# A third edge-weight buffer and a re-pipelined prologue and attention phase in the two-layer graph kernel

A Trainium2 kernel in raw Bass, reviewed for correctness before it was run.

## The reference

~~~python
import numpy as np
import jax
import jax.numpy as jnp
def _softmax(x, axis=-1):
    return jax.nn.softmax(x, axis=axis)
def _gelu(x):
    return jax.nn.gelu(x, approximate=True)
def _silu(x):
    return jax.nn.silu(x)
def _sigmoid(x):
    return jax.nn.sigmoid(x)
def _layernorm(x, axis=-1, eps=1e-05):
    m = jnp.mean(x, axis=axis, keepdims=True)
    v = jnp.var(x, axis=axis, keepdims=True)
    return (x - m) / jnp.sqrt(v + eps)
def _scatter_add(tgt, idx, src, axis=0):
    return tgt.at[idx].add(src)
def _segment_sum(src, seg, n):
    return jax.ops.segment_sum(src, seg, n)
kernel_name = 'mk_adj_preln_d2_adj_r2_3a23d5'
def setup_inputs(seed: int=0):
    np.random.seed(seed)
    _w = jnp.asarray
    def _rec_inputs():
        import jax
        import jax.numpy as jnp
        _gk = jax.random.key(seed)
        x = -0.000929 + 1 * jax.random.normal(jax.random.fold_in(_gk, 1), (4096, 128), jnp.float32)
        _a = jax.random.bernoulli(jax.random.fold_in(_gk, 2), 0.00390625, (4096, 4096))
        _a = jnp.logical_or(_a, jnp.eye(4096, dtype=bool))
        _af = _a.astype(jnp.float32)
        adj = _af
        return (x, adj)
    x, adj = _rec_inputs()
    def _L0_gnn_setup():
        import jax, jax.numpy as jnp
        import numpy as np
        N, DIN, DOUT = (4096, 128, 128)
        NEG = -9000000000000000.0
        ALPHA = 0.2
        key = jax.random.key(seed)
        kx, ka, kw, ks, kr = jax.random.split(key, 5)
        X = jax.random.normal(kx, (N, DIN), dtype=jnp.float32)
        A = (jax.random.uniform(ka, (N, N)) < 0.01).astype(jnp.float32)
        A = A.at[jnp.arange(N), jnp.arange(N)].set(1.0)
        lim_w = float(np.sqrt(6.0 / (DIN + DOUT)))
        W = jax.random.uniform(kw, (DOUT, DIN), jnp.float32, -lim_w, lim_w)
        b = jnp.zeros((DOUT,), jnp.float32)
        lim_a = float(np.sqrt(6.0 / (DOUT + 1)))
        a_s = jax.random.uniform(ks, (DOUT, 1), jnp.float32, -lim_a, lim_a)
        a_r = jax.random.uniform(kr, (DOUT, 1), jnp.float32, -lim_a, lim_a)
        return {'X': X, 'A': A, 'W': W, 'b': b, 'a_s': a_s, 'a_r': a_r}
    _L0_gnn_all = _L0_gnn_setup()
    _L0_gnn_in = {k: v for k, v in _L0_gnn_all.items() if k in ('W', 'b', 'a_s', 'a_r')}
    del _L0_gnn_all
    def _L1_gnn_setup():
        import jax, jax.numpy as jnp
        import numpy as np
        N, D = (4096, 128)
        EDGE_PROB = 0.005
        COS_EPS = 1e-08
        key = jax.random.key(seed)
        kx, ka = jax.random.split(key)
        x = jax.random.normal(kx, (N, D), dtype=jnp.float32)
        adj = (jax.random.uniform(ka, (N, N)) < EDGE_PROB).astype(jnp.float32)
        return {'t': jnp.float32(0.0), 'x': x, 'adj': adj, 'alpha': jnp.float32(0.5), 'beta': jnp.float32(1.0)}
    _L1_gnn_all = _L1_gnn_setup()
    _L1_gnn_in = {k: v for k, v in _L1_gnn_all.items() if k in ('t', 'alpha', 'beta')}
    del _L1_gnn_all
    return {'x': x, 'adj': adj, 'L0_gnn_W': _L0_gnn_in['W'], 'L0_gnn_b': _L0_gnn_in['b'], 'L0_gnn_a_s': _L0_gnn_in['a_s'], 'L0_gnn_a_r': _L0_gnn_in['a_r'], 'L1_gnn_t': _L1_gnn_in['t'], 'L1_gnn_alpha': _L1_gnn_in['alpha'], 'L1_gnn_beta': _L1_gnn_in['beta']}
def reference(x, adj, L0_gnn_W, L0_gnn_b, L0_gnn_a_s, L0_gnn_a_r, L1_gnn_t, L1_gnn_alpha, L1_gnn_beta):
    import jax
    import jax.numpy as jnp
    def _L0_gnn_ref(X, A, W, b, a_s, a_r):
        import jax, jax.numpy as jnp
        import numpy as np
        N, DIN, DOUT = (4096, 128, 128)
        NEG = -9000000000000000.0
        ALPHA = 0.2
        H = X @ W.T + b
        s = H @ a_s
        r = H @ a_r
        e = jax.nn.leaky_relu(A * s + A * r.T, negative_slope=ALPHA)
        masked = jnp.where(A > 0, e, NEG)
        att = jax.nn.softmax(masked, axis=1)
        H_out = att @ H
        return H_out
    def _L1_gnn_ref(t, x, adj, alpha, beta):
        import jax, jax.numpy as jnp
        import numpy as np
        N, D = (4096, 128)
        EDGE_PROB = 0.005
        COS_EPS = 1e-08
        deg = jnp.clip(adj.sum(axis=1), 1.0)
        dis = deg ** (-0.5)
        adj_norm = dis[:, None] * adj * dis[None, :]
        diffusion = adj_norm @ x - x
        norms = jnp.maximum(jnp.linalg.norm(x, axis=-1), COS_EPS)
        sim = x @ x.T / (norms[:, None] * norms[None, :])
        attn = jax.nn.softmax(beta * sim * adj, axis=1)
        attn = jax.lax.stop_gradient(attn)
        return diffusion + jax.nn.sigmoid(alpha) * (attn @ x - x)
    h = jnp.maximum(_layernorm(x, axis=-1), 0.0)
    x = x + _L0_gnn_ref(h, adj, L0_gnn_W, L0_gnn_b, L0_gnn_a_s, L0_gnn_a_r)
    h = jnp.maximum(_layernorm(x, axis=-1), 0.0)
    x = x + _L1_gnn_ref(L1_gnn_t, h, adj, L1_gnn_alpha, L1_gnn_beta)
    return x
_drawn_inputs = setup_inputs
def setup_inputs(seed=0):
    import zlib
    import numpy as np
    out = dict(_drawn_inputs(seed))
    spreads = {'L0_gnn_b': (0.0, 0.1)}
    factors = {}
    for name, (base, spread) in spreads.items():
        noise = np.random.default_rng([zlib.crc32(name.encode()), seed]).standard_normal(out[name].shape)
        drawn = base * np.exp(spread * noise) if base else spread * noise
        out[name] = jnp.asarray(drawn.astype(out[name].dtype))
    for name, factor in factors.items():
        out[name] = (out[name] * factor).astype(out[name].dtype)
    return out
~~~

## The kernel before

This version passed the check below.

Parts that the change does not touch are left out, as marked.

~~~python
from contextlib import ExitStack
import concourse.bass as bass
from concourse import mybir
ALU = mybir.AluOpType
ACT = mybir.ActivationFunctionType
F32 = mybir.dt.float32
F16 = mybir.dt.float16
BF16 = mybir.dt.bfloat16
U8 = mybir.dt.uint8
U16 = mybir.dt.uint16
AX = mybir.AxisListType
P = 128
SLOPE = 0.2
LN_EPS = 1e-5
COS_EPS = 1e-8
HN_SCALE = 256.0
DH_SCALE = 1024.0
H_SCALE = 64.0
EDGE = 4.0
Y_SCALE = 16.0
def gat_then_cosine_diffusion(nc, x, adjT, WT, params, out):
    N, D = x.shape
    T = N // P
    CW = 1024
    C = N // CW
    R = CW // P
    HW = CW // 2
    RH = R // 2
    A = D + 1
    BK = 3
    NT = C * T
    SLOTS = 4
    ASLOTS = 4
    TP = T // 2
# ... lines 35 to 38 left out
    BANKS = [(k, min(BK, R - BK * k)) for k in range((R + BK - 1) // BK)]
    def wait(engine, semaphore, value):
        if not (isinstance(value, int) and value <= 0):
            engine.wait_ge(semaphore, value)
    with ExitStack() as ctx:
        def sb(name, shape, dt=F32):
            return ctx.enter_context(nc.sbuf_tensor(name, shape, dt))
        def sem(name):
            return ctx.enter_context(nc.semaphore(name))
# ... lines 48 to 69 left out
        disd = sb("disd", [P, T])
        vj = sb("vj", [P, T])
        gj = sb("gj", [P, T])
        rden = sb("rden", [P, R])
        sc = sb("sc", [P, 16])
        (C_RMAX, C_RTOP, C_M8R, C_M2R, C_MBS, C_BAS, C_EMA, C_SIG, C_MSIG,
         C_BSC, C_NB, C_E0, C_AS, C_T) = range(14)
        def col(k):
            return sc[:, k:k + 1]
        def row(ap, t):
            return ap[:, bass.ds(t, 1), :].squeeze(1)
        def flat(ap):
            return ap.rearrange("p a b -> p (a b)")
        SHIFT = 16
        cb = cbuf[:, SHIFT:SHIFT + N]
        h1 = cbuf[:, SHIFT:SHIFT + N].rearrange("p (t d) -> p t d", d=D)
        hp = cbuf[:, :].bitcast(F16)[:, 0:T * (2 * D + 1)].rearrange("p (t a) -> p t a", a=2 * D + 1)
        late = flat(adj8[:, NT - T:NT, :]).bitcast(F32)
        h0 = late[:, 0:T * D].rearrange("p (t d) -> p t d", d=D)
        h0T = late[:, T * D:2 * T * D]
        wk = flat(adj8[:, NT - T - 4:NT - T, :]).bitcast(F32)
        par_sb = wk[:, 0:4 * P + 4]
        w_sb, as_sb, bc_sb = wk[:, 0:P], wk[:, P:2 * P], wk[:, 2 * P:3 * P]
        ar_as = wk[:, 3 * P:3 * P + 2]
        alpha, beta = wk[:, 3 * P + 2:3 * P + 3], wk[:, 3 * P + 3:3 * P + 4]
        brow = wk[:, 3 * P + 4:4 * P + 5]
        wtr = wk[:, 4 * P + 8:4 * P + 8 + A]
        ws_sb = wk[:, 6 * P:7 * P]
        adj_pairs = flat(adj8[:, :, :]).bitcast(U16).rearrange("p (n i) -> p n i", i=HW)
        dh = flat(stage[:, :, :]).bitcast(F16).rearrange("p (t k d) -> p t k d", k=2, d=D)
        yp = flat(stage[:, 0:2, :]).bitcast(F16).rearrange("p (b k i) -> p b k i", b=2, k=2)
        fin = flat(stage[:, 2:4, :])[:, 0:R * A].rearrange("p (r a) -> p r a", a=A)
        hnT = flat(gbuf[:, :, :])[:, 0:N].bitcast(F16).rearrange("p (k i) -> p k i", k=2)
        hn = flat(degs[:, :, :]).bitcast(F32).rearrange("p (t d) -> p t d", d=D)
        tot = degb[:, :].bitcast(F32)[:, 0:A]
        a16 = wt[:, 0, :].bitcast(BF16).rearrange("p (s i) -> p s i", s=ASLOTS)
        hparts = wt[:, 1, :].bitcast(F16).rearrange("p (k t d) -> p k t d", k=2, d=D)
        ps = ctx.enter_context(nc.psum_tensor("ps", [P, 8, 512], F32))
        def area(k):
            return flat(ps[:, 2 * k:2 * k + 2, :])
        def first_bank(c):
            return 4 * (c % 2)
        def acc(fb, r, width):
            b, o = bank(r)
            return ps[:, fb + b, o:o + width]
        def accs(fb, k, n):
            return ps[:, fb + k, 0:n * A].rearrange("p (r a) -> p r a", a=A)
        x_loaded = [sem(f"x_loaded{q}") for q in range(C)]
        w_loaded = sem("w_loaded")
        stage_loaded = [sem(f"stage_loaded{s}") for s in range(SLOTS)]
        adj_kept = sem("adj_kept")
        consts_ready = sem("consts_ready")
        pow_asked = sem("pow_asked")
        pow_done = sem("pow_done")
        dve_step = sem("dve_step")
        wprod_ready = sem("wprod_ready")
        wprod_kept = sem("wprod_kept")
        nmr_ready = sem("nmr_ready")
        h0_ready = [sem(f"h0_ready{q}") for q in range(C)]
        h0T_psum = sem("h0T_psum")
        h0T_ready = sem("h0T_ready")
        H_psum = sem("H_psum")
        H_kept = sem("H_kept")
# ... lines 133 to 138 left out
        vg_ready = sem("vg_ready")
        c_raw = sem("c_raw")
        scal_ready = sem("scal_ready")
        g_ready = sem("g_ready")
# ... lines 143 to 182 left out
        POW_NORM = 3 * C + 1
        block = ctx.enter_context(nc.Block())
        @block.sync
        def _(sp):
            sp.dma_start(par_sb, params).then_inc(w_loaded, 16)
            sp.dma_start(wtr[:, 0:D], WT).then_inc(w_loaded, 16)
            for q in range(C):
                sp.dma_start(res[:, q * R:(q + 1) * R, :], xt[:, q * R:(q + 1) * R, :]).then_inc(x_loaded[q], 16)
            def load(c, g, first):
                for s in range(SLOTS):
                    if not first:
                        sp.wait_ge(adj_kept, c * T + g * SLOTS + s - (SLOTS - 1))
                    sp.dma_start(stage[:, s, :], at[c, g * SLOTS + s]).then_inc(stage_loaded[s], 16)
            load(0, 0, True)
# ... lines 197 to 206 left out
        def _(pool):
# ... lines 208 to 220 left out
            asks.append((invn, 2, slice(0, T)))
            for k, (dst, src, w) in enumerate(asks):
                pool.wait_ge(pow_asked, k + 1)
                nc.gpsimd.tensor_tensor(dst[:, w], pow_in[:, src, w], half[:, w], ALU.pow).then_inc(pow_done, 1)
        @block.scalar
        def _(act):
            def normalize(dst, t):
                return nc.scalar.activation(dst, res[:, t, :], ACT.Relu, bias=nmr[:, t:t + 1], scale=rstd[:, t:t + 1])
            act.wait_ge(wprod_ready, 1)
            nc.scalar.activation(wtr[:, D:A], ps[:, 7, 128:129], ACT.Copy).then_inc(wprod_kept, 1)
            nc.scalar.activation(brow[:, D:A], ps[:, 7, 130:131], ACT.Copy).then_inc(wprod_kept, 1)
            nc.scalar.activation(col(C_BAS), ps[:, 7, 131:132], ACT.Copy).then_inc(wprod_kept, 1)
            nc.scalar.activation(ws_sb, ps[:, 7, 0:P], ACT.Copy).then_inc(wprod_kept, 1)
            nc.scalar.activation(col(C_EMA), alpha, ACT.Exp, scale=-1.0).then_inc(scal_ready, 1)
            for q in range(C):
                act.wait_ge(h0T_psum, q + 1)
                nc.scalar.activation(h0T[:, q * CW:(q + 1) * CW], area(q % 2), ACT.Copy).then_inc(h0T_ready, 1)
                if q % 2 == 0:
                    act.wait_ge(nmr_ready, q // 2 + 1)
                    for t in range(R):
                        ins = normalize(h0[:, (q + 1) * R + t, :], (q + 1) * R + t)
                    ins.then_inc(h0_ready[q + 1], 1)
            def keep(g):
                for s in range(SLOTS):
                    act.wait_ge(stage_loaded[s], 16 * g + 16)
                    nc.scalar.activation(adj8[:, g * SLOTS + s, :], stage[:, s, :], ACT.Copy,
                                         scale=EDGE).then_inc(adj_kept, 1)
            keep(0)
            act.wait_ge(shift_ready, 1)
            nc.scalar.activation(gj[:, :], gbuf[:, :, D], ACT.Exp, bias=col(C_M2R), scale=SLOPE).then_inc(vg_ready, 1)
            nc.scalar.activation(vj[:, :], gbuf[:, :, D], ACT.Exp, bias=col(C_M8R), scale=1 - SLOPE).then_inc(vg_ready, 1)
            def c_exp(q):
                act.wait_ge(s_psum, q + 1)
                nc.scalar.activation(cb[:, q * CW:(q + 1) * CW], area(0 if q == 0 else 2), ACT.Exp, bias=col(C_MBS),
                                     scale=-(1 - SLOPE)).then_inc(c_raw, 1)
            GC = T // SLOTS
            c_exp(0)
            nc.scalar.activation(col(C_E0), col(C_NB), ACT.Exp).then_inc(scal_ready, 1)
            for q in range(1, C):
                with act.Fori((1, 2, 6)[q - 1], (2, 6, 9)[q - 1]) as g:
                    keep(g)
                c_exp(q)
            def norm1(c):
                act.wait_ge(nmr_ready, C // 2 + 1 + c)
                for t in range(c * R, (c + 1) * R):
                    ins = normalize(h1[:, t, :], t)
                ins.then_inc(h1_ready, 1)
            AHEAD = 5
            with act.Fori(9, GC + AHEAD) as g:
                keep(g)
            act.wait_ge(g_ready, C)
            for c in range(C - 1):
                norm1(c)
                with act.Fori((c + 1) * GC + AHEAD, min((c + 2) * GC + AHEAD, C * GC)) as g:
                    keep(g)
            def dis_h(q):
                act.wait_ge(pow_done, POW_DIS(q))
                for t in range(q * R, (q + 1) * R):
                    ins = nc.scalar.activation(dh[:, t, 0, :], h1[:, t, :], ACT.Copy, scale=dis[:, t:t + 1])
                ins.then_inc(dh_hi, 1)
            def squares(q):
                act.wait_ge(h1_ready, q + 1)
                if q >= 1:
                    act.wait_ge(ssq_ready, q)
                for t in range(R):
                    ins = nc.scalar.activation(area(1)[:, t * D:(t + 1) * D], h1[:, q * R + t, :], ACT.Square,
                                               accum_out=ssq[:, q * R + t:q * R + t + 1])
                ins.then_inc(ssq_ready, 1)
            act.wait_ge(adj_kept, NT)
            for q in range(C - 1):
                dis_h(q)
            act.wait_ge(acc_free, C - 1)
            for q in range(C - 1):
                squares(q)
            def widen(c, hf, g):
                for s in range(ASLOTS // 2, ASLOTS):
                    k = (2 * c + hf) * T + g * ASLOTS + s
                    wait(act, a16_used, k - (ASLOTS - 1))
                    nc.scalar.activation(a16[:, s, :], adj8[:, c * T + g * ASLOTS + s, hf * HW:(hf + 1) * HW],
                                         ACT.Copy).then_inc(a16_act, 1)
# ... lines 301 to 305 left out
            def hnT_high(sub, hf):
                act.wait_ge(hnT_psum, sub)
                w = bass.ds((sub - 1) * HW, HW)
                nc.scalar.activation(hnT[:, 0, w], ps[:, 4 + hf, :], ACT.Copy).then_inc(hnT_hi, 1)
            def beside_diffusion(c, hf):
# ... lines 311 to 313 left out
                if first:
                    widen(c, hf, 1)
                    norm1(C - 1)
                    act.wait_ge(h1_ready, C)
                    dis_h(C - 1)
                    squares(C - 1)
# ... lines 320 to 326 left out
                for g in range(2, GC):
                    widen(c, hf, g)
                    if first and g == 5:
                        act.wait_ge(pow_done, POW_NORM)
                        act.wait_ge(degb_ready, C)
                        make_hn(c, hf)
            act.wait_ge(p_used, NT)
            beside_diffusion(0, 0)
            beside_diffusion(0, 1)
# ... lines 336 to 338 left out
            hnT_high(2 * C, 1)
            def expo(n, par):
                act.wait_ge(z_ready, n + 1)
                nc.scalar.activation(area(par), area(par), ACT.Exp, bias=col(C_NB),
                                     scale=col(C_BSC)).then_inc(q_ready, 1)
            def y_high(n, par):
                act.wait_ge(y_ready, n + 1)
                wait(act, y_used, n - 1)
                nc.scalar.activation(yp[:, par, 0, :], wt[:, par, :], ACT.Copy,
                                     scale=Y_SCALE).then_inc(yhi_ready, 1)
            act.wait_ge(a16_used, 2 * NT)
            expo(0, 0)
            expo(1, 1)
            y_high(0, 0)
            expo(2, 0)
            y_high(1, 1)
            with act.Fori(1, NT // 2 - 1) as k:
                expo(2 * k + 1, 1)
                y_high(2 * k, 0)
                expo(2 * k + 2, 0)
                y_high(2 * k + 1, 1)
            expo(NT - 1, 1)
            y_high(NT - 2, 0)
            y_high(NT - 1, 1)
        @block.tensor
        def _(pe):
            pe.wait_ge(w_loaded, 16 * 2)
            pe.matmul(ps[:, 7, 0:P], w_sb, as_sb, start=True, stop=True)
            pe.matmul(ps[:, 7, 128:129], w_sb, ar_as[:, 0:1], start=True, stop=True)
            pe.matmul(ps[:, 7, 130:132], bc_sb, ar_as, start=True, stop=True).then_inc(wprod_ready, 1)
            pe.wait_ge(consts_ready, 7)
            def turn_h0(q):
                pe.wait_ge(h0_ready[q], 1)
                if q >= 2:
                    pe.wait_ge(h0T_ready, q - 1)
                for t in range(R):
                    mm = pe.transpose(area(q % 2)[:, t * P:(t + 1) * P], h0[:, q * R + t, :], ident[:, :])
                mm.then_inc(h0T_psum, 1)
            turn_h0(0)
            for q in range(C):
                if q + 1 < C:
                    turn_h0(q + 1)
                pe.wait_ge(h0T_ready, q + 1)
                if q == 0:
                    pe.wait_ge(wprod_kept, 4)
                if q >= 1:
                    pe.wait_ge(H_kept, q)
                for t in range(R):
                    mm = pe.matmul(acc(4, t, A), h0T[:, (q * R + t) * P:(q * R + t + 1) * P], wtr,
                                   start=True, stop=True)
                mm.then_inc(H_psum, 1)
            def scores(q):
                for f in range(CW // 512):
                    mm = pe.matmul(ps[:, (0 if q == 0 else 4) + f, :], ws_sb,
                                   h0T[:, q * CW + f * 512:q * CW + (f + 1) * 512], start=True, stop=True)
                mm.then_inc(s_psum, 1)
            scores(0)
            pe.wait_ge(rmax_part, 1)
            pe.transpose(ps[0:1, 7, 256:256 + P], col(C_RMAX), ident[:, :]).then_inc(rmax_row, 1)
            pe.wait_ge(rmax_one, 1)
            pe.matmul(ps[:, 7, 400:401], ones[:, :], sc[0:1, C_RTOP:C_RTOP + 1],
                      start=True, stop=True).then_inc(rmax_all, 1)
            def attend(c, k, first=False):
                fb = first_bank(c)
                for par in range(2):
                    n = c * T + 2 * k + par
                    pe.wait_ge(p_ready, n + 1)
                    for r in range(R):
                        mm = pe.matmul(acc(fb, r, A), wt[:, par, r * P:(r + 1) * P], gbuf[:, 2 * k + par, :],
                                       start=first and par == 0 and r % BK == 0, stop=False, skip_group_check=True)
                    mm.then_inc(p_used, 1)
            def degrees(c):
                pe.wait_ge(degb_ready, c + 1)
                for r in range(R):
                    mm = pe.matmul(ps[:, first_bank(c) + 3, r:r + 1], degb[:, r * P:(r + 1) * P], onesb[:, 0:1],
                                   start=r == 0, stop=r == R - 1, skip_group_check=True)
                mm.then_inc(deg_psum, 1)
            for c in range(C):
                if c == 1:
                    pe.wait_ge(c_raw, C)
                if c >= 2:
                    pe.wait_ge(acc_free, c - 1)
                attend(c, 0, True)
                if c == 0:
                    scores(1)
                    for q in range(1, C):
                        pe.wait_ge(g_ready, q + 1)
                        attend(c, q)
                    for q in range(2, C):
                        with pe.Fori(2 * (q - 1), 2 * q) as kk:
                            attend(c, 2 * kk)
                            attend(c, 2 * kk + 1)
                        pe.wait_ge(c_raw, q)
                        scores(q)
                    rest = 4 * (C - 1)
                else:
                    attend(c, 1)
                    degrees(c - 1)
                    rest = 2
                with pe.Fori(rest // 2, TP // 2) as kk:
                    attend(c, 2 * kk)
                    attend(c, 2 * kk + 1)
            degrees(C - 1)
            def diffuse(c, hf, t):
                k = (2 * c + hf) * (T // 2) + (t // ASLOTS) * (ASLOTS // 2) + t % (ASLOTS // 2) + 1
                pe.wait_ge(a16_dve if t % ASLOTS < ASLOTS // 2 else a16_act, k)
                if t % R == 0:
                    pe.wait_ge(dh_lo, t // R + 1)
                for r in range(RH):
                    mm = pe.matmul(ps[:, 2 * hf + r // 2, (r % 2) * 2 * D:(r % 2 + 1) * 2 * D],
                                   a16[:, t % ASLOTS, r * P:(r + 1) * P], dh[:, t, :, :].rearrange("p k d -> p (k d)"),
                                   start=t == 0 and r % 2 == 0, stop=t == T - 1, skip_group_check=True)
                mm.then_inc(a16_used, 1)
            def diffuse_half(c, hf):
                pe.wait_ge(d_free[hf], c + 1)
# ... lines 454 to 456 left out
                for t in range(RH):
                    mm = pe.transpose(ps[:, 4 + hf, t * P:(t + 1) * P], hn[:, t, :], ident[:, :])
                mm.then_inc(hnT_psum, 1)
                for t in range(T - ASLOTS, T):
                    diffuse(c, hf, t)
            with pe.Fori(0, C) as c:
                diffuse_half(c, 0)
                pe.wait_ge(ssq_ready, C)
                diffuse_half(c, 1)
            def cosine(c, t, n, par):
                wait(pe, y_ready, n - 1)
                if isinstance(n, int) and n < 2:
                    pe.wait_ge(d_free[par], C + 1)
                for a, b in ((0, 0), (0, 1), (1, 0)):
                    for f in range(CW // 512):
                        mm = pe.matmul(ps[:, 2 * par + f, :], hnT[:, a, bass.ds(t * P, P)],
                                       hnT[:, b, bass.ds(c * CW + f * 512, 512)],
                                       start=(a, b) == (0, 0), stop=a == 1, skip_group_check=True)
                mm.then_inc(z_ready, 1)
            def weigh(t, n, par, first=False):
                pe.wait_ge(ylo_ready, n + 1)
                for r in range(R):
# ... lines 479 to 482 left out
                    mm = pe.matmul(acc(4, r, A), lo, hp[:, t, 0:A], start=False, stop=False, skip_group_check=True)
                mm.then_inc(y_used, 1)
            cosine(0, 0, 0, 0)
            cosine(0, 1, 1, 1)
            pe.wait_ge(hnT_lo, 2 * C)
            pe.wait_ge(hp_ready, C)
            for t in range(T):
                pe.matmul(ps[:, 7, 0:A], ones16[:, :], hp[:, t, 0:A], start=(t == 0), stop=False, skip_group_check=True)
                mm = pe.matmul(ps[:, 7, 0:D], ones16[:, :], hp[:, t, A:A + D], start=False, stop=(t == T - 1),
                               skip_group_check=True)
            mm.then_inc(tot_psum, 1)
            cosine(0, 2, 2, 0)
            AHEAD = 3
            for c in range(C):
                for t in range(4):
                    n = c * T + t
                    cosine(c, t + AHEAD, n + AHEAD, (t + AHEAD) % 2)
                    if t == 0 and c >= 1:
                        pe.wait_ge(acc_free, C + c)
                    weigh(t, n, t % 2, t == 0)
                with pe.Fori(1, T // 4 - 1) as g:
                    for s in range(4):
                        cosine(c, 4 * g + s + AHEAD, c * T + 4 * g + s + AHEAD, (s + AHEAD) % 2)
# ... lines 506 to 514 left out
        def _(dve):
            class Chain:
                def __init__(self, semaphore, base=0):
                    self.semaphore, self.base, self.k = semaphore, base, 0
                def link(self, ins):
                    self.k += 1
                    ins.then_inc(self.semaphore, 1)
                    dve.wait_ge(self.semaphore, self.base + self.k)
            pro = Chain(dve_step)
            def statistics(c, m=0):
                for t in range(R):
                    ins = nc.vector.bn_stats(bst[:, t, :], res[:, c * R + t, :])
                pro.link(ins)
                for t in range(R):
                    ins = nc.vector.bn_aggr(mv[:, m, t, :], bst[:, t, :])
                pro.link(ins)
                nc.vector.tensor_scalar(pow_in[:, 0, c * R:(c + 1) * R], mv[:, m, :, 1], LN_EPS, None,
                                        ALU.add).then_inc(pow_asked, 1)
            def mean_shift(c, answer, m=0):
                dve.wait_ge(pow_done, answer)
                w = slice(c * R, (c + 1) * R)
                nc.vector.scalar_tensor_tensor(out=nmr[:, w], in0=mv[:, m, :, 0], scalar=-1.0, in1=rstd[:, w],
                                               op0=ALU.mult, op1=ALU.mult).then_inc(nmr_ready, 1)
            def center(q, m):
                w = slice(q * R, (q + 1) * R)
                pro.link(nc.vector.tensor_tensor(h0[:, w, :], res[:, w, :],
                                                 mv[:, m, :, 0:1].broadcast_to([P, R, D]), ALU.subtract))
            def norm0(q):
                dve.wait_ge(pow_done, POW_LN0[q])
                w = slice(q * R, (q + 1) * R)
                nc.vector.scalar_tensor_tensor(
                    out=h0[:, w, :], in0=h0[:, w, :], scalar=0.0, in1=rstd[:, w].unsqueeze(2).broadcast_to([P, R, D]),
                    op0=ALU.max, op1=ALU.mult).then_inc(h0_ready[q], 1)
            def keep_H(q):
                dve.wait_ge(H_psum, q + 1)
                for k, n in BANKS:
                    t0 = q * R + k * BK
                    ins = nc.vector.tensor_tensor(gbuf[:, t0:t0 + n, :], accs(4, k, n),
                                                  brow.unsqueeze(1).broadcast_to([P, n, A]), ALU.add)
                ins.then_inc(H_kept, 1)
            dve.wait_ge(x_loaded[0], 16)
            statistics(0, 0)
            dve.wait_ge(x_loaded[1], 16)
            statistics(1, 1)
            center(0, 0)
            norm0(0)
            mean_shift(1, POW_LN0[1], 1)
            dve.wait_ge(x_loaded[2], 16)
            statistics(2, 0)
            dve.wait_ge(x_loaded[3], 16)
            statistics(3, 1)
            center(2, 0)
            norm0(2)
            mean_shift(3, POW_LN0[3], 1)
            dve.wait_ge(scal_ready, 1)
            pro.link(nc.vector.tensor_scalar(col(C_T), col(C_EMA), 1.0, None, ALU.add))
            pro.link(nc.vector.reciprocal(col(C_SIG), col(C_T)))
            nc.vector.tensor_scalar(col(C_MSIG), col(C_SIG), -1.0, -1.0, ALU.mult, ALU.add)
            nc.vector.tensor_scalar(col(C_BSC), beta, 1.0 / HN_SCALE ** 2, None, ALU.mult)
            nc.vector.scalar_tensor_tensor(out=col(C_NB), in0=beta, scalar=-1.0, in1=beta, op0=ALU.mult, op1=ALU.min)
            dve.wait_ge(wprod_kept, 4)
            pro.link(nc.vector.tensor_scalar(col(C_AS), col(C_BAS), -(1 - SLOPE), None, ALU.mult))
            for q in range(C):
                keep_H(q)
            dve.wait_ge(H_kept, C)
            nc.vector.tensor_reduce(col(C_RMAX), gbuf[:, :, D], AX.X, ALU.max).then_inc(rmax_part, 1)
            dve.wait_ge(rmax_row, 1)
            nc.vector.tensor_reduce(sc[0:1, C_RTOP:C_RTOP + 1], ps[0:1, 7, 256:256 + P], AX.X,
# ... lines 583 to 587 left out
            def scale_H(q):
                w = slice(q * R, (q + 1) * R)
                nc.vector.tensor_tensor(gbuf[:, w, 0:D], gbuf[:, w, 0:D],
                                        gj[:, w].unsqueeze(2).broadcast_to([P, R, D]), ALU.mult)
                nc.vector.tensor_copy(gbuf[:, w, D], gj[:, w]).then_inc(g_ready, 1)
            def cap_c(q):
                dve.wait_ge(c_raw, q + 1)
                w = slice(q * CW, (q + 1) * CW)
                nc.vector.tensor_scalar(cb[:, w], cb[:, w], 1.0, None, ALU.min).then_inc(c_ready, 1)
            def edge_weights(c, t, par, first=False):
                n = c * T + t
                dve.wait_ge(adj_kept, n + 1)
                if not first:
                    dve.wait_ge(p_used, n - 1)
                nc.vector.scalar_tensor_tensor(out=wt[:, par, :], in0=cb[:, c * CW:(c + 1) * CW],
                                               scalar=vj[:, bass.ds(t, 1)], in1=adj8[:, n, :],
                                               op0=ALU.max, op1=ALU.mult).then_inc(p_ready, 1)
            def count_edges(c, k):
                m = c * TP + k
                if isinstance(k, int) and k == 0:
                    return
                if isinstance(k, int) and k == 1:
                    wait(dve, degb_ready, c)
                    before = adj_pairs[:, 2 * m - 2:2 * m, :]
                else:
                    dve.wait_ge(count_step, m - 1)
                    before = degs[:, :, :]
                nc.vector.tensor_tensor(degs[:, :, :], before, adj_pairs[:, bass.ds(2 * m, 2), :],
                                        ALU.add).then_inc(count_step, 1)
            def sum_counts(c):
                dve.wait_ge(count_step, (c + 1) * TP - 1)
                wait(dve, deg_psum, c)
                even, odd = (degs[:, k, :].bitcast(U8) for k in range(2))
                nc.vector.tensor_tensor(degb[:, :], even, odd, ALU.add).then_inc(degb_ready, 1)
                dve.sem_inc(count_step, 1)
            def edge_pair(c, k, first=False):
                edge_weights(c, 2 * k, 0, first)
                edge_weights(c, 2 * k + 1, 1, first)
                count_edges(c, k)
            def ask_dis(c):
                dve.wait_ge(deg_psum, c + 1)
                nc.vector.tensor_scalar(pow_in[:, 1, c * R:(c + 1) * R], ps[:, first_bank(c) + 3, 0:R], EDGE,
                                        1.0 / (EDGE * DH_SCALE ** 2), ALU.max, ALU.mult).then_inc(pow_asked, 1)
            def add_attention(c):
                fb = first_bank(c)
                dve.wait_ge(p_used, (c + 1) * T)
                for k, n in BANKS:
                    ins = nc.vector.reciprocal(rden[:, k * BK:k * BK + n], accs(fb, k, n)[:, :, D])
                pro.link(ins)
                for r in range(R):
                    dst = res[:, c * R + r, :]
                    ins = nc.vector.scalar_tensor_tensor(out=dst, in0=acc(fb, r, D), scalar=rden[:, r:r + 1],
                                                         in1=dst, op0=ALU.mult, op1=ALU.add)
                ins.then_inc(acc_free, 1)
            def x1_statistics(c):
                dve.wait_ge(acc_free, c + 1)
                statistics(c)
            dve.wait_ge(vg_ready, 2)
            scale_H(0)
            cap_c(0)
            dve.wait_ge(c_ready, 1)
            edge_weights(0, 0, 0, True)
            edge_weights(0, 1, 1, True)
            scale_H(1)
            scale_H(2)
            edge_pair(0, 1)
            scale_H(3)
            edge_pair(0, 2)
            edge_pair(0, 3)
            with dve.Fori(2, TP // 2) as kk:
                edge_pair(0, 2 * kk)
                edge_pair(0, 2 * kk + 1)
            sum_counts(0)
            for c in range(1, C):
                cap_c(c)
                dve.wait_ge(c_ready, c + 1)
                edge_pair(c, 0)
                add_attention(c - 1)
                edge_pair(c, 1)
                edge_pair(c, 2)
                ask_dis(c - 1)
                x1_statistics(c - 1)
                edge_pair(c, 3)
                mean_shift(c - 1, POW_LN1(c - 1))
                with dve.Fori(2, TP // 2) as kk:
                    edge_pair(c, 2 * kk)
                    edge_pair(c, 2 * kk + 1)
                sum_counts(c)
            def dis_h_low(q):
                dve.wait_ge(dh_hi, q + 1)
                for t in range(q * R, (q + 1) * R):
                    ins = nc.vector.scalar_tensor_tensor(out=dh[:, t, 1, :], in0=h1[:, t, :], scalar=dis[:, t:t + 1],
                                                         in1=dh[:, t, 0, :], op0=ALU.mult, op1=ALU.subtract)
                ins.then_inc(dh_lo, 1)
            def widen(c, hf, g):
                for s in range(ASLOTS // 2):
                    k = (2 * c + hf) * T + g * ASLOTS + s
                    wait(dve, a16_used, k - (ASLOTS - 1))
                    nc.vector.tensor_copy(a16[:, s, :],
                                          adj8[:, c * T + g * ASLOTS + s, hf * HW:(hf + 1) * HW]).then_inc(a16_dve, 1)
            def take_diffusion(chain, c, hf, part):
                dve.wait_ge(a16_used, (2 * c + hf + 1) * T)
                for r in range(RH):
                    tile = c * R + hf * RH + r
                    o = (r % 2) * 2 * D + part * D
                    ins = nc.vector.scalar_tensor_tensor(
                        out=row(res, tile), in0=ps[:, 2 * hf + r // 2, o:o + D], scalar=disd[:, bass.ds(tile, 1)],
                        in1=row(res, tile), op0=ALU.mult, op1=ALU.add)
                if part:
                    chain.link(ins)
# ... lines 698 to 717 left out
            def beside_diffusion(chain, c, hf):
                sub = 2 * c + hf
                for g in range(T // ASLOTS):
# ... lines 721 to 724 left out
                    if g == 2:
                        take_diffusion(chain, c - 1 + hf, 1 - hf, 0)
                    if g == 3 and hf == 0:
                        drop_h1(chain, c)
                    if g == 3 and hf == 1:
                        split_h1(chain, c)
                    if g == 4 and hf == 1:
                        place_hp(c)
            nc.vector.tensor_scalar(disd[:, 0:TP], dis[:, 0:TP], 1.0 / (EDGE * DH_SCALE ** 2), None,
                                    ALU.mult).then_inc(d_free[0], 1)
            dis_h_low(0)
            dve.wait_ge(p_used, NT)
            widen(0, 0, 0)
            add_attention(C - 1)
            ask_dis(C - 1)
            x1_statistics(C - 1)
            dis_h_low(1)
            mean_shift(C - 1, POW_LN1(C - 1))
            nc.vector.tensor_scalar(disd[:, TP:T], dis[:, TP:T], 1.0 / (EDGE * DH_SCALE ** 2), None,
                                    ALU.mult).then_inc(d_free[1], 1)
            widen(0, 0, 1)
            dis_h_low(2)
            widen(0, 0, 2)
            widen(0, 0, 3)
            drop_h1(pro, 0)
# ... lines 750 to 757 left out
            beside_diffusion(pro, 0, 1)
            with dve.Fori(1, C) as c:
                chain = Chain(d_step, (c - 1) * 4)
                beside_diffusion(chain, c, 0)
# ... lines 762 to 764 left out
            take_diffusion(pro, C - 1, 1, 0)
            def mask(n, par):
                dve.wait_ge(q_ready, n + 1)
                wait(dve, ylo_ready, n - 1)
                nc.vector.scalar_tensor_tensor(out=wt[:, par, :], in0=area(par), scalar=col(C_E0),
                                               in1=adj8[:, n, :], op0=ALU.subtract, op1=ALU.mult).then_inc(y_ready, 1)
            def y_low(n, par):
                dve.wait_ge(yhi_ready, n + 1)
                nc.vector.scalar_tensor_tensor(out=yp[:, par, 1, :], in0=wt[:, par, :], scalar=Y_SCALE,
                                               in1=yp[:, par, 0, :], op0=ALU.mult,
                                               op1=ALU.subtract).then_inc(ylo_ready, 1)
            def take_sums(c):
# ... lines 777 to 779 left out
                for k, n in BANKS:
                    ins = nc.vector.tensor_tensor(fin[:, k * BK:k * BK + n, :], accs(4, k, n),
                                                  tot[:, :].unsqueeze(1).broadcast_to([P, n, A]), ALU.add)
                ins.then_inc(acc_free, 1)
            def finish(c):
                dve.wait_ge(acc_free, C + 1 + c)
                pro.link(nc.vector.reciprocal(rden[:, :], fin[:, :, D]))
                pro.link(nc.vector.tensor_scalar(rden[:, :], rden[:, :], col(C_SIG), None, ALU.mult))
# ... lines 788 to 821 left out
def kernel(**inputs):
# ... lines 823 to 829 left out
    W = _np.asarray(inputs["L0_gnn_W"])
# ... lines 831 to 839 left out
    args = [nc.dram_tensor(k, v.shape, _mybir.dt.from_np(v.dtype), kind="ExternalInput").ap()
            for k, v in arrays.items()]
    args.append(nc.dram_tensor("out", x.shape, _mybir.dt.from_np(x.dtype), kind="ExternalOutput").ap())
# ... lines 843 to 846 left out
~~~

## The change

The change lets VectorE run further ahead of TensorE in the attention layer by rotating edge weights through three buffers for the first three column chunks. The extra buffer `wt3` is placed in the tail of `adj8`, whose adjacency blocks arrive last; the final chunk returns to two buffers. Loops are regrouped into three pairs per trip so the buffer index stays static. The per-chunk epilogue (denominators, residual add, layer-norm statistics) is spread in small pieces between edge pairs, and the prologue reorders transposes, projections and scores so the engines wait less.

~~~diff
--- before.py
+++ after.py
@@ -86,8 +86,9 @@
         hp = cbuf[:, :].bitcast(F16)[:, 0:T * (2 * D + 1)].rearrange("p (t a) -> p t a", a=2 * D + 1)
         late = flat(adj8[:, NT - T:NT, :]).bitcast(F32)
         h0 = late[:, 0:T * D].rearrange("p (t d) -> p t d", d=D)
         h0T = late[:, T * D:2 * T * D]
+        wt3 = flat(adj8[:, NT - 4:NT, :]).bitcast(F32)
         wk = flat(adj8[:, NT - T - 4:NT - T, :]).bitcast(F32)
         par_sb = wk[:, 0:4 * P + 4]
         w_sb, as_sb, bc_sb = wk[:, 0:P], wk[:, P:2 * P], wk[:, 2 * P:3 * P]
         ar_as = wk[:, 3 * P:3 * P + 2]
@@ -113,8 +114,13 @@
             b, o = bank(r)
             return ps[:, fb + b, o:o + width]
         def accs(fb, k, n):
             return ps[:, fb + k, 0:n * A].rearrange("p (r a) -> p r a", a=A)
+        def buffers(c):
+            return 3 if c < C - 1 else 2
+        def weights(n, c):
+            b = n % buffers(c)
+            return wt3 if b == 2 else wt[:, b, :]
         x_loaded = [sem(f"x_loaded{q}") for q in range(C)]
         w_loaded = sem("w_loaded")
         stage_loaded = [sem(f"stage_loaded{s}") for s in range(SLOTS)]
         adj_kept = sem("adj_kept")
@@ -234,13 +240,13 @@
             nc.scalar.activation(col(C_EMA), alpha, ACT.Exp, scale=-1.0).then_inc(scal_ready, 1)
             for q in range(C):
                 act.wait_ge(h0T_psum, q + 1)
                 nc.scalar.activation(h0T[:, q * CW:(q + 1) * CW], area(q % 2), ACT.Copy).then_inc(h0T_ready, 1)
-                if q % 2 == 0:
-                    act.wait_ge(nmr_ready, q // 2 + 1)
-                    for t in range(R):
-                        ins = normalize(h0[:, (q + 1) * R + t, :], (q + 1) * R + t)
-                    ins.then_inc(h0_ready[q + 1], 1)
+                if q == 0:
+                    act.wait_ge(nmr_ready, 1)
+                    for t in range(R, 2 * R):
+                        ins = normalize(h0[:, t, :], t)
+                    ins.then_inc(h0_ready[1], 1)
             def keep(g):
                 for s in range(SLOTS):
                     act.wait_ge(stage_loaded[s], 16 * g + 16)
                     nc.scalar.activation(adj8[:, g * SLOTS + s, :], stage[:, s, :], ACT.Copy,
@@ -260,9 +266,9 @@
                 with act.Fori((1, 2, 6)[q - 1], (2, 6, 9)[q - 1]) as g:
                     keep(g)
                 c_exp(q)
             def norm1(c):
-                act.wait_ge(nmr_ready, C // 2 + 1 + c)
+                act.wait_ge(nmr_ready, 2 + c)
                 for t in range(c * R, (c + 1) * R):
                     ins = normalize(h1[:, t, :], t)
                 ins.then_inc(h1_ready, 1)
             AHEAD = 5
@@ -373,12 +379,9 @@
                     pe.wait_ge(h0T_ready, q - 1)
                 for t in range(R):
                     mm = pe.transpose(area(q % 2)[:, t * P:(t + 1) * P], h0[:, q * R + t, :], ident[:, :])
                 mm.then_inc(h0T_psum, 1)
-            turn_h0(0)
-            for q in range(C):
-                if q + 1 < C:
-                    turn_h0(q + 1)
+            def project(q):
                 pe.wait_ge(h0T_ready, q + 1)
                 if q == 0:
                     pe.wait_ge(wprod_kept, 4)
                 if q >= 1:
@@ -391,54 +394,66 @@
                 for f in range(CW // 512):
                     mm = pe.matmul(ps[:, (0 if q == 0 else 4) + f, :], ws_sb,
                                    h0T[:, q * CW + f * 512:q * CW + (f + 1) * 512], start=True, stop=True)
                 mm.then_inc(s_psum, 1)
+            turn_h0(0)
+            project(0)
+            turn_h0(1)
+            turn_h0(2)
+            project(1)
+            turn_h0(3)
+            project(2)
+            pe.wait_ge(h0T_ready, C)
             scores(0)
+            project(3)
             pe.wait_ge(rmax_part, 1)
             pe.transpose(ps[0:1, 7, 256:256 + P], col(C_RMAX), ident[:, :]).then_inc(rmax_row, 1)
             pe.wait_ge(rmax_one, 1)
             pe.matmul(ps[:, 7, 400:401], ones[:, :], sc[0:1, C_RTOP:C_RTOP + 1],
                       start=True, stop=True).then_inc(rmax_all, 1)
-            def attend(c, k, first=False):
+            def attend(c, k, k0=0):
                 fb = first_bank(c)
-                for par in range(2):
-                    n = c * T + 2 * k + par
-                    pe.wait_ge(p_ready, n + 1)
+                for t in (2 * k, 2 * k + 1):
+                    n = c * T + t
+                    pe.wait_ge(p_ready, 2 * k0 + n + 1)
                     for r in range(R):
-                        mm = pe.matmul(acc(fb, r, A), wt[:, par, r * P:(r + 1) * P], gbuf[:, 2 * k + par, :],
-                                       start=first and par == 0 and r % BK == 0, stop=False, skip_group_check=True)
+                        mm = pe.matmul(acc(fb, r, A), weights(n, c)[:, r * P:(r + 1) * P], row(gbuf, 2 * k0 + t),
+                                       start=t == 0 and isinstance(k0, int) and r % BK == 0, stop=False,
+                                       skip_group_check=True)
                     mm.then_inc(p_used, 1)
+            def attend_three(c, k, k0=0):
+                for m in range(k, k + 3):
+                    attend(c, m, k0)
             def degrees(c):
                 pe.wait_ge(degb_ready, c + 1)
                 for r in range(R):
                     mm = pe.matmul(ps[:, first_bank(c) + 3, r:r + 1], degb[:, r * P:(r + 1) * P], onesb[:, 0:1],
                                    start=r == 0, stop=r == R - 1, skip_group_check=True)
                 mm.then_inc(deg_psum, 1)
             for c in range(C):
-                if c == 1:
-                    pe.wait_ge(c_raw, C)
-                if c >= 2:
-                    pe.wait_ge(acc_free, c - 1)
-                attend(c, 0, True)
                 if c == 0:
+                    attend(0, 0)
                     scores(1)
                     for q in range(1, C):
                         pe.wait_ge(g_ready, q + 1)
                         attend(c, q)
                     for q in range(2, C):
-                        with pe.Fori(2 * (q - 1), 2 * q) as kk:
-                            attend(c, 2 * kk)
-                            attend(c, 2 * kk + 1)
+                        attend_three(0, C + 3 * (q - 2))
                         pe.wait_ge(c_raw, q)
                         scores(q)
-                    rest = 4 * (C - 1)
+                    done = C + 3 * (C - 2)
                 else:
-                    attend(c, 1)
-                    degrees(c - 1)
-                    rest = 2
-                with pe.Fori(rest // 2, TP // 2) as kk:
-                    attend(c, 2 * kk)
-                    attend(c, 2 * kk + 1)
+                    if c == 1:
+                        pe.wait_ge(c_raw, C)
+                    else:
+                        pe.wait_ge(acc_free, c - 1)
+                    for k in range(4):
+                        attend(c, k)
+                        if k == 1:
+                            degrees(c - 1)
+                    done = 4
+                with pe.Fori(0, (TP - done) // 3) as kk:
+                    attend_three(c, done, 3 * kk)
             degrees(C - 1)
             def diffuse(c, hf, t):
                 k = (2 * c + hf) * (T // 2) + (t // ASLOTS) * (ASLOTS // 2) + t % (ASLOTS // 2) + 1
                 pe.wait_ge(a16_dve if t % ASLOTS < ASLOTS // 2 else a16_act, k)
@@ -520,17 +535,21 @@
                     self.k += 1
                     ins.then_inc(self.semaphore, 1)
                     dve.wait_ge(self.semaphore, self.base + self.k)
             pro = Chain(dve_step)
-            def statistics(c, m=0):
-                for t in range(R):
+            def row_stats(c, rows):
+                for t in rows:
                     ins = nc.vector.bn_stats(bst[:, t, :], res[:, c * R + t, :])
                 pro.link(ins)
+            def ask_rstd(c, m=0):
                 for t in range(R):
                     ins = nc.vector.bn_aggr(mv[:, m, t, :], bst[:, t, :])
                 pro.link(ins)
                 nc.vector.tensor_scalar(pow_in[:, 0, c * R:(c + 1) * R], mv[:, m, :, 1], LN_EPS, None,
                                         ALU.add).then_inc(pow_asked, 1)
+            def statistics(c, m=0):
+                row_stats(c, range(R))
+                ask_rstd(c, m)
             def mean_shift(c, answer, m=0):
                 dve.wait_ge(pow_done, answer)
                 w = slice(c * R, (c + 1) * R)
                 nc.vector.scalar_tensor_tensor(out=nmr[:, w], in0=mv[:, m, :, 0], scalar=-1.0, in1=rstd[:, w],
@@ -564,9 +583,10 @@
             dve.wait_ge(x_loaded[3], 16)
             statistics(3, 1)
             center(2, 0)
             norm0(2)
-            mean_shift(3, POW_LN0[3], 1)
+            center(3, 1)
+            norm0(3)
             dve.wait_ge(scal_ready, 1)
             pro.link(nc.vector.tensor_scalar(col(C_T), col(C_EMA), 1.0, None, ALU.add))
             pro.link(nc.vector.reciprocal(col(C_SIG), col(C_T)))
             nc.vector.tensor_scalar(col(C_MSIG), col(C_SIG), -1.0, -1.0, ALU.mult, ALU.add)
@@ -593,21 +613,20 @@
             def cap_c(q):
                 dve.wait_ge(c_raw, q + 1)
                 w = slice(q * CW, (q + 1) * CW)
                 nc.vector.tensor_scalar(cb[:, w], cb[:, w], 1.0, None, ALU.min).then_inc(c_ready, 1)
-            def edge_weights(c, t, par, first=False):
+            def edge_weights(c, t, t0=0):
                 n = c * T + t
-                dve.wait_ge(adj_kept, n + 1)
-                if not first:
-                    dve.wait_ge(p_used, n - 1)
-                nc.vector.scalar_tensor_tensor(out=wt[:, par, :], in0=cb[:, c * CW:(c + 1) * CW],
-                                               scalar=vj[:, bass.ds(t, 1)], in1=adj8[:, n, :],
+                dve.wait_ge(adj_kept, t0 + n + 1)
+                wait(dve, p_used, t0 + n + 1 - buffers(c))
+                nc.vector.scalar_tensor_tensor(out=weights(n, c), in0=cb[:, c * CW:(c + 1) * CW],
+                                               scalar=vj[:, bass.ds(t0 + t, 1)], in1=row(adj8, t0 + n),
                                                op0=ALU.max, op1=ALU.mult).then_inc(p_ready, 1)
-            def count_edges(c, k):
-                m = c * TP + k
-                if isinstance(k, int) and k == 0:
+            def count_edges(c, k, k0=0):
+                m = k0 + c * TP + k
+                if isinstance(k0, int) and k == 0:
                     return
-                if isinstance(k, int) and k == 1:
+                if isinstance(k0, int) and k == 1:
                     wait(dve, degb_ready, c)
                     before = adj_pairs[:, 2 * m - 2:2 * m, :]
                 else:
                     dve.wait_ge(count_step, m - 1)
@@ -619,61 +638,71 @@
                 wait(dve, deg_psum, c)
                 even, odd = (degs[:, k, :].bitcast(U8) for k in range(2))
                 nc.vector.tensor_tensor(degb[:, :], even, odd, ALU.add).then_inc(degb_ready, 1)
                 dve.sem_inc(count_step, 1)
-            def edge_pair(c, k, first=False):
-                edge_weights(c, 2 * k, 0, first)
-                edge_weights(c, 2 * k + 1, 1, first)
-                count_edges(c, k)
+            def edge_pair(c, k, k0=0):
+                edge_weights(c, 2 * k, 2 * k0)
+                edge_weights(c, 2 * k + 1, 2 * k0)
+                count_edges(c, k, k0)
+            def edge_pairs(c, done):
+                with dve.Fori(0, (TP - done) // 3) as kk:
+                    for k in range(done, done + 3):
+                        edge_pair(c, k, 3 * kk)
             def ask_dis(c):
                 dve.wait_ge(deg_psum, c + 1)
                 nc.vector.tensor_scalar(pow_in[:, 1, c * R:(c + 1) * R], ps[:, first_bank(c) + 3, 0:R], EDGE,
                                         1.0 / (EDGE * DH_SCALE ** 2), ALU.max, ALU.mult).then_inc(pow_asked, 1)
-            def add_attention(c):
-                fb = first_bank(c)
+            def invert_den(c):
                 dve.wait_ge(p_used, (c + 1) * T)
                 for k, n in BANKS:
-                    ins = nc.vector.reciprocal(rden[:, k * BK:k * BK + n], accs(fb, k, n)[:, :, D])
+                    ins = nc.vector.reciprocal(rden[:, k * BK:k * BK + n], accs(first_bank(c), k, n)[:, :, D])
                 pro.link(ins)
-                for r in range(R):
+            def add_attention(c, rows):
+                for r in rows:
                     dst = res[:, c * R + r, :]
-                    ins = nc.vector.scalar_tensor_tensor(out=dst, in0=acc(fb, r, D), scalar=rden[:, r:r + 1],
+                    ins = nc.vector.scalar_tensor_tensor(out=dst, in0=acc(first_bank(c), r, D), scalar=rden[:, r:r + 1],
                                                          in1=dst, op0=ALU.mult, op1=ALU.add)
-                ins.then_inc(acc_free, 1)
-            def x1_statistics(c):
-                dve.wait_ge(acc_free, c + 1)
-                statistics(c)
+                if R - 1 in rows:
+                    ins.then_inc(acc_free, 1)
+            low, high = range(R // 2), range(R // 2, R)
             dve.wait_ge(vg_ready, 2)
             scale_H(0)
             cap_c(0)
             dve.wait_ge(c_ready, 1)
-            edge_weights(0, 0, 0, True)
-            edge_weights(0, 1, 1, True)
+            edge_weights(0, 0)
+            edge_weights(0, 1)
             scale_H(1)
             scale_H(2)
             edge_pair(0, 1)
             scale_H(3)
             edge_pair(0, 2)
             edge_pair(0, 3)
-            with dve.Fori(2, TP // 2) as kk:
-                edge_pair(0, 2 * kk)
-                edge_pair(0, 2 * kk + 1)
-            sum_counts(0)
+            edge_pairs(0, 4)
+            cap_c(1)
             for c in range(1, C):
-                cap_c(c)
                 dve.wait_ge(c_ready, c + 1)
-                edge_pair(c, 0)
-                add_attention(c - 1)
+                edge_weights(c, 0)
+                sum_counts(c - 1)
+                edge_weights(c, 1)
                 edge_pair(c, 1)
+                invert_den(c - 1)
+                add_attention(c - 1, low)
                 edge_pair(c, 2)
+                add_attention(c - 1, high)
+                edge_pair(c, 3)
                 ask_dis(c - 1)
-                x1_statistics(c - 1)
-                edge_pair(c, 3)
+                dve.wait_ge(acc_free, c)
+                row_stats(c - 1, low)
+                edge_pair(c, 4)
+                row_stats(c - 1, high)
+                edge_pair(c, 5)
+                ask_rstd(c - 1)
+                edge_pair(c, 6)
                 mean_shift(c - 1, POW_LN1(c - 1))
-                with dve.Fori(2, TP // 2) as kk:
-                    edge_pair(c, 2 * kk)
-                    edge_pair(c, 2 * kk + 1)
-                sum_counts(c)
+                if c + 1 < C:
+                    cap_c(c + 1)
+                edge_pairs(c, 7)
+            sum_counts(C - 1)
             def dis_h_low(q):
                 dve.wait_ge(dh_hi, q + 1)
                 for t in range(q * R, (q + 1) * R):
                     ins = nc.vector.scalar_tensor_tensor(out=dh[:, t, 1, :], in0=h1[:, t, :], scalar=dis[:, t:t + 1],
@@ -734,11 +763,13 @@
                                     ALU.mult).then_inc(d_free[0], 1)
             dis_h_low(0)
             dve.wait_ge(p_used, NT)
             widen(0, 0, 0)
-            add_attention(C - 1)
             ask_dis(C - 1)
-            x1_statistics(C - 1)
+            invert_den(C - 1)
+            add_attention(C - 1, range(R))
+            dve.wait_ge(acc_free, C)
+            statistics(C - 1)
             dis_h_low(1)
             mean_shift(C - 1, POW_LN1(C - 1))
             nc.vector.tensor_scalar(disd[:, TP:T], dis[:, TP:T], 1.0 / (EDGE * DH_SCALE ** 2), None,
                                     ALU.mult).then_inc(d_free[1], 1)
~~~

## The check

The check is the build for the chip, then a run in the instruction-level simulator with its race detector on. The run must end, and the outputs must be finite and agree with the reference within bounds. The ways it can end:

A. it passes
B. a data race: two accesses to the same memory (SBUF, PSUM or DRAM) that nothing orders, a PSUM bank conflict among them
C. a semaphore race: a wait that different increments can meet, or an increment or clear that is not ordered with a wait and can change what the wait sees
D. deadlock or hang: instructions wait on each other for ever, whether the build finds the cycle, the simulator stops, or the run times out
E. NaN or inf turns up in an output or on the way
F. wrong values: finite, but they differ from the reference by more than the check allows
G. a read of memory that was never written or still holds another tile's data, or an access out of bounds
H. the build refuses the kernel: no space, an operand or instruction that the hardware rules do not allow, or a check of the builder such as low-precision accumulation
I. the chip stops the program with an error

## The review, before the run

Sizes: T=32, C=4, R=8, CW=1024, NT=128, TP=16.

**Least trusted: the memory under `wt3`.** `wt3 = flat(adj8[:, NT - 4:NT, :]).bitcast(F32)` is blocks 124..127. `adj_pairs` gives 512 U16 per block, so a block is 1024 bytes and `wt3` is 1024 floats.
- `late` is blocks 96..127, or 8192 floats, and `h0T = late[:, T * D:2 * T * D]` is floats 4096..8191.
- `wt3` is floats 7168..8191, which is exactly `h0T[:, 3072:4096]`, the q=3 quarter.

That quarter has two TensorE readers.
- `project(3)` is safe. It precedes `H_psum`, `keep_H(3)` and every edge weight.
- `scores(3)` is not. It reads `h0T[:, q * CW + f * 512:...]` in chunk 0 after `attend_three(0, 7)`, when n=0..19 have been attended.

VectorE first writes `wt3` at n=2. There `wait(dve, p_used, t0 + n + 1 - buffers(c))` is a wait for 0 and is skipped. By `scores(3)`, the writes for n=2, 5, ..., 17 have replaced the transposed features.

Ordering against `scores(3)`:
- n=17 is ordered before it, since TensorE waited `p_ready` 18 to attend it.
- n=23 is ordered after it. It waits `p_used` 21, and n=20 is attended after `scores(3)`.
- n=20 (20 % 3 = 2) is unordered. It waits `p_used` 18 and `adj_kept` 21. The first is met before TensorE attends n=18 and n=19; the second by `keep(5)`, before `c_exp(2)`.
- Before `scores(3)`, TensorE waits `p_ready` up to 20 at most, and `c_raw` 3. `c_raw` comes from ScalarE, whose waits here (`stage_loaded`, `s_psum`) carry nothing of the n=20 write.

So a VectorE write and a TensorE read of the same SBUF bytes have no order in either direction. Without a detector, chunk 3's `cb` would still come from edge weights and the values would be wrong.

**Late end of `wt3`: safe.** The last user is n=95. `keep(31)` follows `norm1(2)`, which waits `nmr_ready` 4. `mean_shift(2)` follows `invert_den(2)`, which waits `p_used` 96.

**Buffer rotation: safe.** Loop offsets are 6*kk in tiles, so n % 3 stays static and agrees on both engines. At the 3-to-2 switch, n=96 waits `p_used` 95 (`wt[0]` last held n=93), and n=97 waits 96 (`wt[1]` last held n=94).

**Trip counts: safe.** TensorE covers 10+6 pairs in chunk 0, then 4+12. VectorE covers 4+12, then 7+9. Each totals 16.

**`nmr_ready`: safe.** One increment from the first layer norm plus four later; `norm1(c)` waits 2+c.

**Adjacency lead: safe.** Before `mean_shift(c-1)`, chunks 1, 2 and 3 need `adj_kept` 46, 78 and 110. Blocks 52, 84 and 116 are kept by then, so there is no cycle.

**Degrees: safe.** `sum_counts(c-1)` runs before `edge_weights(c, 1)`, so `degrees(c-1)` after pair 1 gets `degb_ready`. `count_step` still gains 16 per chunk.

**Power requests: safe.** `ask_dis` still precedes the statistics request in each chunk, the last included.

**PSUM: safe.** `scores(0)` writes banks 0 and 1 after `h0T_ready` reaches C. `project(3)` uses banks 4..6. Attention alternates halves under `acc_free`, and chunk 1 waits `c_raw` C before reusing banks 4 and 5.

**Prologue: safe.** `turn_h0(2)` and `turn_h0(3)` wait `h0T_ready` 1 and 2. `norm0(3)` increments `h0_ready[3]` in place of ScalarE. The split statistics and reciprocals stay linked through `pro`.

**Numerics and build.** The overwritten scores come from sparse, shifted weights and are then capped at 1, so they should stay finite. The new views match `wt[:, b, :]` in width and dtype.

Chances: A 4%, B 77%, C 1%, D 2%, E 1%, F 12%, G 1%, H 1%, I 1%.

Forecast: B

## The result

The version failed with a data race.

~~~text
RaceCondition: Single-core race (core 0)
READ(adj8) without proper synchronization with prior op WRITE(adj8) which is DVE instruction #137, but this READ is only synchronized with DVE instructions through #135.
Prior Instruction I-4925 : DVE TensorScalarPtr out=[dt.float32@adj8_set+31744:[[32768, 128], [1, 1024]]] in=[dt.float32@cbuf_set+16:[[4128, 128], [1, 1024]], dt.float32@vj_set:R[DVE_tmp_4930][[32, 128], [1, 1]], dt.uint8@adj8_set:R[DVE_tmp_4934][[131072, 128], [1, 1024]]] op0=AluOpType.max reverse0=False op1=AluOpType.mult reverse1=False apply_transpose=False is_tensor_scalar_addr=False is_scalar_tensor_tensor=True is_tensor_tensor_scan=False negate_second_output=False  update:S[p_ready]++1
Current Instruction I-1466 :  PE Matmult wait:S[c_raw]>=3 out=[dt.float32@ps_set+2048:[[4096, 128], [1, 512]]] in=[dt.float32@adj8_set+31744:[[32768, 128], [1, 512]], dt.float32@adj8_set+24320:[[32768, 128], [1, 128]]] start_tensor_calc=True stop_tensor_calc=True tile_size=(128, 128) tile_position=(0, 0) 
~~~

## The repair

A later version passed the same check. Against the failing version:

~~~diff
--- before.py
+++ after.py
@@ -79,20 +79,20 @@
         def row(ap, t):
             return ap[:, bass.ds(t, 1), :].squeeze(1)
         def flat(ap):
             return ap.rearrange("p a b -> p (a b)")
         SHIFT = 16
         cb = cbuf[:, SHIFT:SHIFT + N]
         h1 = cbuf[:, SHIFT:SHIFT + N].rearrange("p (t d) -> p t d", d=D)
         hp = cbuf[:, :].bitcast(F16)[:, 0:T * (2 * D + 1)].rearrange("p (t a) -> p t a", a=2 * D + 1)
         late = flat(adj8[:, NT - T:NT, :]).bitcast(F32)
-        h0 = late[:, 0:T * D].rearrange("p (t d) -> p t d", d=D)
-        h0T = late[:, T * D:2 * T * D]
+        h0T = late[:, 0:T * D]
+        h0 = late[:, T * D:2 * T * D].rearrange("p (t d) -> p t d", d=D)
         wt3 = flat(adj8[:, NT - 4:NT, :]).bitcast(F32)
         wk = flat(adj8[:, NT - T - 4:NT - T, :]).bitcast(F32)
         par_sb = wk[:, 0:4 * P + 4]
         w_sb, as_sb, bc_sb = wk[:, 0:P], wk[:, P:2 * P], wk[:, 2 * P:3 * P]
         ar_as = wk[:, 3 * P:3 * P + 2]
         alpha, beta = wk[:, 3 * P + 2:3 * P + 3], wk[:, 3 * P + 3:3 * P + 4]
         brow = wk[:, 3 * P + 4:4 * P + 5]
         wtr = wk[:, 4 * P + 8:4 * P + 8 + A]
         ws_sb = wk[:, 6 * P:7 * P]
~~~

## Why

**The memory.** `adj8` holds `NT` = 128 blocks of 1024 bytes per partition, so one block is 256 fp32 values.

- `wt3 = flat(adj8[:, NT - 4:NT, :]).bitcast(F32)` starts at 124 × 256 = 31744 and is 1024 values long.
- `late` starts at block 96, which is float 24576. `h0T = late[:, T * D:2 * T * D]` therefore starts at 24576 + 4096 = 28672.
- The quarter that `scores(3)` reads begins at 28672 + 3 × 1024 = 31744.

The third weight buffer and the last quarter of `h0T` are the same bytes.

**The read in the message.** It is TensorE's first matmul of `scores(3)`.
- Its moving operand is `adj8_set+31744` with 512 columns, the f=0 half.
- Its other operand, `adj8_set+24320`, is `ws_sb`: 23552 + 768.
- Its output at `ps_set+2048` is bank 4.
- Its `wait:S[c_raw]>=3` is `pe.wait_ge(c_raw, q)` with q=3.

**The write in the message.** It covers 1024 floats at 31744, so it is an `edge_weights` call with n % 3 == 2. Its tile index sits in a register and is not printed, but it can be counted out.
- Before `scores(3)`, `attend_three(0, C + 3 * (q - 2))` with q=3 attends pairs 7, 8 and 9. The last `p_ready` wait is for 20, which is the write for n=19.
- In VectorE's order, n=19 is followed by the `count_edges` of pair 9, and then by n=20.
- If n=19 is #135, then n=20 is #137, the two numbers in the message. The next `wt3` write, n=23, would be four instructions later still.

**Why nothing orders them.** The n=20 write waits `adj_kept` 21 and `p_used` 18. Both can be met before `scores(3)`. TensorE's wait on `c_raw` comes from ScalarE's `c_exp`, whose waits carry nothing of that write.

**The race is only part of the fault.** The writes for n=2, 5, 8, 11, 14 and 17 are properly ordered before `scores(3)` through `p_ready`. They had already replaced the transposed features. A wait that held n=20 back until `scores(3)` had finished would answer this report, yet `scores(3)` would still read edge weights (not run).

**The repair.** The two lines that define `h0T` and `h0` change places. `h0T` now lies in blocks 96 to 111 and `h0` in blocks 112 to 127, so `wt3` covers tiles 24 to 31 of `h0`.
- Those tiles are last read by `turn_h0(3)`, which TensorE issues before `project(3)`.
- `project(3)` raises `H_psum` to 4, and `keep_H(3)` waits for that on VectorE before any edge weight is computed.
- The writers of those tiles, `center(3, 1)` and `norm0(3)`, are on VectorE itself and come no later than the increment of `h0_ready[3]`, which `turn_h0(3)` waits for, so the same wait in `keep_H(3)` covers them.

The new place of `h0T` is safe as well. ScalarE reaches block 96 with `keep(24)`, long after `c_exp(3)`, whose `act.wait_ge(s_psum, q + 1)` shows that `scores(3)` has finished.

This cures the fault: `scores(3)` reads features that nobody has overwritten, and the repaired version passes values as well as races.

The buffer rotation, the loops of three pairs, the reordered projections and the split statistics are untouched by the repair and play no part beyond using `wt3`.

**Not settled.** The size of the output error in the failing version is not shown, because the run stopped at the race.

## On a chip

It would do harm on a chip: by the code, six ordered writes replace the last quarter of `h0T` before `scores(3)` reads it, so the factors `cb` of the last chunk come from wrong data at any timing. The n=20 write can also land during the read, since "Trainium Architecture — The Big Picture" in the Trainium skill says the engines run in parallel and are ordered only by semaphores. How far the output would move was not run.

## The review in hindsight

The review named the fault, the letter and the pair of instructions.

The deciding step was to turn each alias into float offsets and see that "`wt3` is floats 7168..8191, which is exactly `h0T[:, 3072:4096]`". It then listed the readers of that quarter separately. `project(3)` was cleared through `H_psum`, and `scores(3)` was left, because it runs inside chunk 0 after edge weights have begun.

The second useful step was to sort the writes into ordered and unordered ones. It placed n=17 before the read, n=23 after it, and n=20 in neither order, which agrees with the distance from #135 to #137 in the message. It also saw that the ordered writes already spoil the values, so the race is not the whole damage.

Its remark that the spoiled scores "should stay finite" is an estimate that no run shows; it did not decide the letter forecast.

## What to carry to other kernels

When a new buffer is laid over a region that already carries aliases, compute its start and length in the same unit as every other view there, and list all readers of each overlapped view. A view may be read by two phases: here the projection finished early, while the score matmuls of q = 1 to 3 run inside the chunk that already fills the new buffer. Check the time up to the buffer's first write as carefully as the time after its last use. If some clobbering writes are ordered before the read, another semaphore wait for the rest does not restore the data; move the overlay, or make the read finish before the first of those writes.
